# A change to a kernel

A Trainium2 kernel in Tile for eight cores. Each change is traced through the code before it is run; then its result is given, and at the end why.

## The inputs

From the reference program:

~~~python
kernel_name = 'mk_macaron_d1_jaxref_r8_aa2826'
_drawn_inputs = setup_float32
def setup_float32(seed: int=0):
    np.random.seed(seed)
    _w = jnp.asarray
    def _L0_attn_setup():
        import jax, jax.numpy as jnp
        import numpy as np
        from math import sqrt
        ROPE_BASE = 6000.0
        def _rope_tables(seq_len, rope_dim, dtype):
            inv_freq = 1.0 / ROPE_BASE ** (jnp.arange(0, rope_dim, 2, dtype=jnp.float32) / rope_dim)
            t = jnp.arange(seq_len, dtype=jnp.float32)
            freqs = jnp.outer(t, inv_freq)
            emb = jnp.concatenate([freqs, freqs], axis=-1)
            return (jnp.cos(emb).astype(dtype), jnp.sin(emb).astype(dtype))
        def _rotate_half(x):
            x1, x2 = jnp.split(x, 2, axis=-1)
            return jnp.concatenate([-x2, x1], axis=-1)
        key = jax.random.key(0)
        k1, k2, k3 = jax.random.split(key, 3)
        B, S, D = (2, 256, 128)
        H, DK = (16, 64)
        x = jax.random.normal(k1, (B, S, D), dtype=jnp.float32)
        W_qkv = jax.random.normal(k2, (3, H, DK, D), dtype=jnp.float32) * 0.02
        W_o = jax.random.normal(k3, (D, H * DK), dtype=jnp.float32) * 0.02
        return {'x': x, 'W_qkv': W_qkv, 'W_o': W_o}
    _L0_attn_in = _L0_attn_setup()
    def _L0_ffn_setup():
        import jax, jax.numpy as jnp
        import numpy as np
        B, S, D, H, DOUT, E, K = (4, 256, 128, 128, 128, 8, 2)
        key = jax.random.key(0)
        k1, k2, k3, k4 = jax.random.split(key, 4)
        x = jax.random.normal(k1, (B, S, D), dtype=jnp.float32)
        Wr = jax.random.normal(k2, (D, E), dtype=jnp.float32) * 0.02
        Wi = jax.random.normal(k3, (E, D, H), dtype=jnp.float32) * 0.02
        Wo = jax.random.normal(k4, (E, H, DOUT), dtype=jnp.float32) * 0.02
        return {'x': x, 'Wr': Wr, 'Wi': Wi, 'Wo': Wo}
    _L0_ffn_in = _L0_ffn_setup()
    _d = {'L0_attn_x': _L0_attn_in['x'], 'L0_attn_W_qkv': _L0_attn_in['W_qkv'], 'L0_attn_W_o': _L0_attn_in['W_o'], 'L0_ffn_Wr': _L0_ffn_in['Wr'], 'L0_ffn_Wi': _L0_ffn_in['Wi'], 'L0_ffn_Wo': _L0_ffn_in['Wo']}
    _x0 = _d['L0_attn_x']
    _d['L0_attn_x'] = jax.random.normal(jax.random.fold_in(jax.random.key(0), 1), (16, 512, 128), dtype=_x0.dtype)
    del _x0
    return _d
def setup_float32(seed=0):
    import zlib
    import numpy as np
    out = dict(_drawn_inputs(seed))
    spreads = {}
    factors = {'L0_attn_W_qkv': 3.395,
     'L0_attn_W_o': 3.444,
     'L0_ffn_Wr': 5.525,
     'L0_ffn_Wi': 4.832,
     'L0_ffn_Wo': 4.82}
    for name, (base, spread) in spreads.items():
        noise = np.random.default_rng([zlib.crc32(name.encode()), seed]).standard_normal(out[name].shape)
        drawn = base * np.exp(spread * noise) if base else spread * noise
        out[name] = jnp.asarray(drawn.astype(out[name].dtype))
    for name, factor in factors.items():
        out[name] = (out[name] * factor).astype(out[name].dtype)
    return out
def setup_inputs():
    return {k: jnp.asarray(v).astype(jnp.bfloat16) for k, v in setup_float32(0).items()}
~~~

## The kernel

This version passes the check below. Parts that the changes do not touch are left out, as marked.

~~~python
import ml_dtypes
import numpy as np
import concourse.bass as bass
import concourse.tile as tile
from concourse import mybir
BF = mybir.dt.bfloat16
F32 = mybir.dt.float32
ACTF = mybir.ActivationFunctionType
ALU = mybir.AluOpType
AX = mybir.AxisListType
S = 512
D = 128
H = 16
DK = 64
E = 8
B = 2
NU = 4
UT = 256
ROPE_BASE = 6000.0
HP = {'OMq', 'OT', 'LTx', 'OM', 'OTq', 'LTs'}
W = (9,1,1,1,1,8,2,3)
SAFE = 1.0e-25
ENG = mybir.EngineType
KEEP = (1,0,0,0)
KEEPQ = (0, 0)
def input_shard_spec():
    return {"L0_attn_x": (("core_a", "core_b", "hbm"), None, None)}
def _rope_table():
    rope_dim = DK // 2
# ... lines 30 to 32 left out
    emb = np.concatenate([freqs, freqs], axis=-1)
    cos, sin = np.cos(emb).T, np.sin(emb).T.copy()
    sin[: rope_dim // 2] *= -1.0
    cos4, sin4 = np.tile(cos, (4, 1)), np.tile(sin, (4, 1))
    tab = np.zeros((128, 2, 2, UT), ml_dtypes.bfloat16)
    for hf in range(2):
        tab[:, hf, 0] = cos4[:, hf * UT : (hf + 1) * UT]
        tab[:, hf, 1] = sin4[:, hf * UT : (hf + 1) * UT]
    return tab.reshape(128, 4 * UT)
class K:
    def __init__(self, tc, ins, outs):
        self.tc, self.nc, self.ins, self.out = tc, tc.nc, ins, outs[0]
    def run(self):
        tc, nc = self.tc, self.nc
        nc.scalar.preload_act_table_set("natural_log_exp_and_others")
        with (
            tc.sbuf_pool(name="per", bufs=1) as per,
            tc.sbuf_pool(name="wk", bufs=2) as wk,
            tc.tile_pool(name="dr", bufs=1, space=bass.MemoryType.DRAM) as dr,
            tc.psum_pool(name="ps", bufs=2) as ps,
        ):
            self.per, self.wk, self.ps, self.dr = per, wk, ps, dr
            every = per.tile([128, NU, 8, 2 * D], BF, name="every")
            self.every = every
            self.flags = per.tile([128, 8, 1], F32, name="flags")
            with tc.collective(
                replica_groups=[list(range(8))],
                shared_outs=[every[:], self.flags[:]],
                sems=NU + 2,
            ) as cc:
                self.cc = cc
                self.loads()
                self.prologue()
                sched = self.schedule()
                n = 0
                while n < 40:
                    k = 2 if n < 12 else 1
                    if k == 2:
                        self.Aquad(n // 8, n % 8)
                    elif n < 24:
                        self.Apair(n // 8, n % 8)
                    else:
                        self.Aq(n // 8 - 3, n % 8)
                    for i in range(n, n + k):
                        for f, *a in sched.get(i, []):
                            if f.__name__ in HP:
                                with tc.high_priority():
                                    f(*a)
                            else:
                                f(*a)
                    n += k
                self.flushA()
                self.guard()
                with tc.high_priority():
                    self.OTq(1, 1)
                    self.OMq(1)
                    self.F2h(7, 1)
                    c = self.ctx["F2", 7]
                    self.ffn_router(c)
                self.products(self.ctx["F2", 4], 1, big=True, act=8)
                self.ffn_sum(self.ctx["F2", 4], 0, 2, "o")
                self.send(2)
                self.products(self.ctx["F2", 6], 0, big=True, act=8)
                self.ffn_sum(self.ctx["F2", 6], 0, 1, "o")
                self.sendq(0)
                with tc.high_priority():
                    self.products(c, 0, big=False, act=0)
                    self.ffn_sum(c, 0, 1)
                    self.sendq(1)
                for u in range(3):
                    cc.wait_inc(cc.sems[u], 16, acquire=[every[:, u]])
                for t in range(2):
                    cc.wait_inc(cc.sems[3 + t], 16, acquire=[every[:, 3, :, t * D : (t + 1) * D]])
            self.store()
            self.fallback()
    def store(self):
        nc = self.nc
        for u in range(NU):
            b, hf = u // 2, u % 2
            for t in range(2):
                dst = self.out.rearrange("(r b) (h t p) d -> b h t p r d", b=B, h=2, t=2)[b, hf, t]
                nc.sync.dma_start(out=dst, in_=self.every[:, u, :, t * D : (t + 1) * D])
    def guard(self):
        nc, wk = self.nc, self.wk
        rcs = self.rcs[:].rearrange("p u m a b -> p (u m a b)")
        chk = wk.tile([128, 128], F32, name="chk", bufs=1)
        ok = wk.tile([128, 1], F32, name="ok", bufs=1)
        self.okc = wk.tile([128, 1], F32, name="okc", bufs=1)
        ones = self.per.tile([128, 128], F32, name="ones")
        nc.gpsimd.memset(ones[:], 1.0)
        nc.vector.tensor_scalar(chk[:], rcs, SAFE, None, ALU.is_ge)
        nc.vector.scalar_tensor_tensor(chk[:], rcs, 1.0 / SAFE, chk[:], ALU.is_le, ALU.mult)
        nc.vector.tensor_reduce(ok[:], chk[:], axis=AX.X, op=ALU.min)
        p = self.ps.tile([128, 1], F32, name="ok_p", tag="o", bufs=2)
        nc.tensor.matmul(p[:], ones[:], ok[:], start=True, stop=True)
        nc.vector.tensor_copy(self.okc[:], p[:])
        self.cc.remote_dma_broadcast_einops(
            self.flags[:], self.okc[:], remote_sem=self.cc.sems[NU + 1], repeat="R p f -> S p R f"
        )
        self.cc.wait_inc(self.cc.sems[NU + 1], 16, acquire=[self.flags[:]])
        tot = wk.tile([128, 1], F32, name="tot", bufs=1)
        nc.vector.reduce_sum(tot[:], self.flags[:].rearrange("p r o -> p (r o)"), axis=AX.X)
        self.toti = wk.tile([128, 1], mybir.dt.int32, name="toti", bufs=1)
        nc.vector.tensor_copy(self.toti[:], tot[:])
    def fallback(self):
        nc, tc = self.nc, self.tc
        n_ok = nc.values_load(self.toti[0:1, 0:1], min_val=0, max_val=1024)
        with tc.If(n_ok < 1024):
            for u in range(NU):
                self.LTs(u)
                self.LTx(u)
                for g in range(4):
                    self.QKa(u, g)
                    self.QKn(u, g)
                if u % 2 == 1:
                    for v in (u - 1, u):
                        self.ats[v] = self.wk.tile([128, 2, H, DK], BF, name="at", bufs=3)
                        for h in range(H):
                            for qt in range(2):
                                self.attend(v, h, qt)
                        for k in range(4):
                            self.OT(v, k)
                        self.OM(v)
            with tc.collective(
                replica_groups=[list(range(8))], shared_outs=[self.every[:]], sems=NU
            ) as cc:
                self.cc = cc
                for u in range(NU):
                    self.F2h(2 * u, 2)
                    c = self.ctx["F2", 2 * u]
                    self.ffn_router(c)
                    for t in range(2):
                        self.products(c, t, big=False)
                    self.ffn_sum(c, 0, 2)
                    self.send(u)
                for u in range(NU):
                    cc.wait_inc(cc.sems[u], 16, acquire=[self.every[:, u]])
            self.store()
    def attend(self, u, h, qt):
        nc, wk = self.nc, self.wk
        b, nk = u // 2, 2 * (u % 2) + qt + 1
        i, j = h // 4, (h % 4) * 32
        s = self.s_ps([128, 4, 128], name="f_p")
        for kt in range(nk):
            for src in (self.rot, self.nop):
                nc.tensor.matmul(
                    s[:, kt],
                    src[u][j : j + 32, i, 0, qt * 128 : qt * 128 + 128],
# ... lines 181 to 185 left out
        sf = wk.tile([128, 4, 128], F32, name="sf", tag="yprod1", bufs=2)
        nc.scalar.activation(sf[:, 0:nk], s[:, 0:nk], ACTF.Copy, scale=0.125)
        nc.gpsimd.affine_select(
            sf[:, nk - 1], sf[:, nk - 1], [[-1, 128]], ALU.is_ge, -3.0e38, base=0, channel_multiplier=1
        )
        mx = wk.tile([128, 1], F32, name="fmx", bufs=2)
        nc.vector.tensor_reduce(
            mx[:], sf[:, 0:nk].rearrange("p a b -> p (a b)"), axis=AX.X, op=ALU.max
        )
        nc.vector.tensor_scalar(mx[:], mx[:], -1.0, None, ALU.mult)
        pe = wk.tile([128, 4, 128], BF, name="pe", tag="yprod2", bufs=8)
        nc.scalar.activation(pe[:, 0:nk], sf[:, 0:nk], ACTF.Exp, bias=mx[:])
        tp = self.w_ps([128, 4, 128], BF, name="ft_p")
        for kt in range(nk):
            nc.tensor.transpose(tp[:, kt], pe[:, kt], self.ident[:])
        pT = wk.tile([128, 4, 128], BF, name="pT", tag="yprod2", bufs=8)
        nc.vector.tensor_copy(pT[:, 0:nk], tp[:, 0:nk])
        o = self.ps.tile([128, DK + 1], F32, name="fo_p", tag="o", bufs=2)
        for kt in range(nk):
            nc.tensor.matmul(
                o[:], pT[:, kt], self.V[2 * b + kt // 2][:, kt % 2, h], start=kt == 0, stop=kt == nk - 1
            )
        rc = wk.tile([128, 1], F32, name="frc", bufs=2)
        nc.vector.reciprocal(rc[:], o[:, DK : DK + 1])
        nc.vector.tensor_scalar(self.ats[u][:, qt, h], o[:, 0:DK], rc[:], None, ALU.mult)
    def prologue(self):
        self.ctx = {}
        with self.tc.manual_schedule(engines={ENG.PE, ENG.Activation, ENG.DVE}):
            self.head()
    def head(self):
        nc, wk = self.nc, self.wk
        self.warm(W[0])
        xin = self.x[:].rearrange("p b t d -> p (b t) d")
        xTb = self.per.tile([128, 8, D], BF, name="xTb1")
        g = self.per.tile([128, 8, E], F32, name="g8")
        st = wk.tile([128, 8, 6], F32, name="bnst")
        mv = wk.tile([128, 8, 2], F32, name="bnmv")
        rs = self.per.tile([128, 8], F32, name="rs8")
        c = dict(nt=8, xin=xin, xTb=xTb, g=g, prods={}, xo=[x[:] for x in self.x1])
        self.ctx["F1"] = c
        cb = [None, None]
        def xt(b):
            p = self.w_ps([128, 4, D], BF, name="xT_p")
            for t in range(4 * b, 4 * b + 4):
                nc.tensor.transpose(p[:, t - 4 * b], xin[:, t], self.ident[:])
                nc.vector.bn_stats(st[:, t], xin[:, t])
            nc.scalar.copy(xTb[:, 4 * b : 4 * b + 4], p[:])
            for t in range(4 * b, 4 * b + 4):
                nc.vector.bn_aggr(mv[:, t], st[:, t])
        def logits(b):
            lp = self.ps.tile([128, 4, E], F32, name="lg_p", tag="o", bufs=2)
            for t in range(4 * b, 4 * b + 4):
                nc.tensor.matmul(lp[:, t - 4 * b], xTb[:, t], self.wrh[:], start=True, stop=False)
                nc.tensor.matmul(lp[:, t - 4 * b], xTb[:, t], self.wrl[:], start=False, stop=True)
            r = rs[:, 4 * b : 4 * b + 4]
            nc.scalar.activation(r, mv[:, 4 * b : 4 * b + 4, 1], ACTF.Ln, bias=self.eps[:])
            nc.scalar.activation(r, r, ACTF.Exp, scale=-0.5)
            lg = wk.tile([128, 4, E], F32, name="lg4")
            nc.vector.tensor_copy(lg[:], lp[:])
            cb[b] = dict(nt=4, lg=lg, rs=r, gout=g[:, 4 * b : 4 * b + 4])
        xt(0)
        self.weights_router()
        self.warm(W[1])
        logits(0)
        p = self.s_ps([128, E, D], name="wiT_p")
        wiT = self.per.tile([128, E, D], BF, name="wiT")
        for e in range(E):
            nc.tensor.matmul(p[:, e], self.wi[:, e], self.cent[:], start=True, stop=True)
        nc.scalar.copy(wiT[:, 0:4], p[:, 0:4])
        nc.scalar.copy(wiT[:, 4:8], p[:, 4:8])
        self.ffn_router(cb[0])
        xt(1)
        self.warm(W[2])
        self.wall = self.per.tile([128, E, D], BF, name="wall")
        q = self.s_ps([128, E, D], name="wall_p")
        for e in range(E):
            nc.tensor.matmul(q[:, e], wiT[:, e], self.wo[:, e], start=True, stop=True)
        nc.scalar.copy(self.wall[:, 0:4], q[:, 0:4])
        nc.scalar.copy(self.wall[:, 4:8], q[:, 4:8])
        self.warm(W[3])
        wq0 = self.transpose8(self.wq_raw[0], "wq_p")
        self.products(c, 0, big=True)
        self.products(c, 1, big=True, act=4)
        self.weights_qk(0, wq0)
        self.weights_qk(1)
        logits(1)
        self.warm(W[4])
        self.ffn_sum(c, 0, 2)
        self.warm(W[5])
        self.LTs(0)
        self.LTx(0)
        self.warm(W[6])
        self.QKa(0, 0, big=True)
        self.QKn(0, 0)
        self.weights_v()
        self.warm(W[7])
        self.ffn_router(cb[1])
        self.VV(0, 0)
        self.VV(0, 1)
    def schedule(self):
        QKa, QKn, V, relay = self.QKa, self.QKn, self.VV, self.relayout
        OT, OM, LTs, LTx = self.OT, self.OM, self.LTs, self.LTx
        c1 = self.ctx["F1"]
        d = {}
        def at(n, *steps):
            d.setdefault(n, []).extend(steps)
        def qk(u, g):
            QKa(u, g)
            QKn(u, g)
        def f1g(t):
            self.gated(c1, t)
            self.gated(c1, t + 1)
        def f1s1(t):
            self.ffn_sum(c1, t, 2)
        def f1s(t):
            self.ffn_sum2(c1, t, 2)
        def f2r(t0):
            self.ffn_router(self.ctx["F2", t0])
        def f2p(t0, t, act=0):
            self.products(self.ctx["F2", t0], t, big=False, act=act)
        def f2s(t0, t, n=2):
            self.ffn_sum(self.ctx["F2", t0], t, n)
        send, sendq = self.send, self.sendq
        F2h = self.F2h
        def f1p():
            self.products(c1, 2, big=False)
            self.products(c1, 3, big=False, act=4)
        at(0, (f1p,), (qk, 0, 1), (qk, 0, 2), (f1s1, 2), (LTs, 1), (self.bcast_gates, c1, 4))
        at(1, (qk, 0, 3), (LTx, 1))
# ... lines 315 to 325 left out
        at(12, (qk, 3, 0), (OT, 0, 0), (OT, 0, 1))
        at(13, (qk, 3, 1), (relay, 3, 0), (V, 3, 0))
        at(14, (qk, 3, 2), (V, 3, 1), (OT, 0, 2), (OT, 0, 3))
        at(15, (qk, 3, 3), (relay, 3, 1), (OM, 0))
        at(17, (OT, 1, 0), (OT, 1, 1))
        at(18, (OT, 1, 2), (OT, 1, 3), (OM, 1))
        at(19, (F2h, 0, 4))
        at(20, (f2r, 0))
        at(21, (f2p, 0, 0, 4))
        at(22, (f2p, 0, 1, 4))
        at(23, (f2s, 0, 0), (f2p, 0, 2, 4))
        at(24, (send, 0), (OT, 2, 0), (OT, 2, 1))
        at(25, (OT, 2, 2), (OT, 2, 3), (f2p, 0, 3, 4))
        at(26, (OM, 2))
        at(27, (f2s, 0, 2), (send, 1))
        at(32, (self.OTq, 0, 0))
        at(33, (self.OTq, 0, 1), (self.OMq, 0))
        at(34, (F2h, 4, 2))
        at(35, (f2r, 4))
        at(35, (F2h, 6, 1))
        at(36, (f2r, 6))
        at(36, (f2p, 4, 0))
        at(38, (self.OTq, 1, 0))
        return d
    def F2h(self, t0, nt):
        nc, wk = self.nc, self.wk
        xin = self.x2a[:, t0 : t0 + nt]
        p = self.w_ps([128, nt, D], name="xTf_p")
        for t in range(nt):
            nc.tensor.transpose(p[:, t], xin[:, t], self.identf[:])
        xTb = wk.tile([128, 4, D], BF, name="xTb")
        xTf = wk.tile([128, 4, D], F32, name="xTf")
        nc.scalar.copy(xTf[:, 0:nt], p[:])
        if nt == 1:
            nc.vector.tensor_copy(xTb[:, 0:nt], p[:])
        else:
            nc.gpsimd.tensor_copy(xTb[:, 0:nt], xTf[:, 0:nt])
        lp = self.w_ps([128, nt, E], name="lg_p")
        for t in range(nt):
            nc.tensor.matmul(lp[:, t], xTf[:, t], self.wrf[:], start=True, stop=True)
        mv, rs = self.stats([xin[:, t] for t in range(nt)], nt)
        lg = wk.tile([128, nt, E], F32, name=f"lg{nt}")
        nc.vector.tensor_copy(lg[:], lp[:])
        self.ctx["F2", t0] = dict(nt=nt, xin=xin, xTb=xTb, lg=lg, prods={}, rs=rs, t0=t0)
    def w_ps(self, shape, dt=F32, name="w"):
        return self.ps.tile(shape, dt, name=name, tag="w", bufs=2)
    def s_ps(self, shape, dt=F32, name="sb"):
        return self.ps.tile(shape, dt, name=name, tag="s", bufs=2)
    def loads(self):
        nc, per, ins = self.nc, self.per, self.ins
        self.x = per.tile([128, B, 4, D], BF, name="x")
        xin = ins["L0_attn_x"].rearrange("b (t p) d -> p b t d", p=128)
        nc.sync.dma_start(out=self.x[:, 0], in_=xin[:, 0])
        self.wr = per.tile([128, E], BF, name="wr")
        nc.sync.dma_start(out=self.wr[:], in_=ins["L0_ffn_Wr"][:, :])
        nc.sync.dma_start(out=self.x[:, 1], in_=xin[:, 1])
        self.wi = per.tile([128, E, D], BF, name="wi")
        nc.scalar.dma_start(out=self.wi[:], in_=ins["L0_ffn_Wi"].rearrange("e d h -> d e h"))
        self.wo = per.tile([128, E, D], BF, name="wo")
        nc.scalar.dma_start(out=self.wo[:], in_=ins["L0_ffn_Wo"].rearrange("e h d -> h e d"))
        self.wq_raw = [self.wk.tile([128, 8, D], BF, name="wq_raw", tag="xg", bufs=4) for _ in range(3)]
        wq = ins["L0_attn_W_qkv"].rearrange("q h (pl j) d -> (h pl) q j d", j=8)
        for q in range(2):
            nc.sync.dma_start(out=self.wq_raw[q][:], in_=wq[:, q])
        tab = nc.inline_tensor(_rope_table(), "rope_c")
        self.tab = per.tile([128, 2, 2, UT], BF, name="tab")
        nc.sync.dma_start(out=self.tab[:].rearrange("p a b c -> p (a b c)"), in_=tab[:, :])
        nc.sync.dma_start(out=self.wq_raw[2][:], in_=wq[:, 2])
        self.wout_raw = per.tile([128, 8, D], BF, name="wout_raw")
        nc.sync.dma_start(
            out=self.wout_raw[:], in_=ins["L0_attn_W_o"].rearrange("d (c k) -> d c k", c=8)
        )
        self.identf = per.tile([128, 128], F32, name="identf")
        nc.gpsimd.memset(self.identf[:], 1.0)
        nc.gpsimd.affine_select(
            self.identf[:], self.identf[:], [[1, 128]], ALU.is_equal, 0.0, base=0, channel_multiplier=-1
        )
        self.zero = per.tile([128, 512], BF, name="zero")
        nc.vector.memset(self.zero[:], 0.0)
        self.wm = self.ps.tile([128, 512], F32, name="warm_p", tag="o", bufs=2)
        self.ident = per.tile([128, 128], BF, name="ident")
        nc.vector.tensor_copy(self.ident[:], self.identf[:])
        self.cent = per.tile([128, 128], BF, name="cent")
        nc.vector.tensor_scalar(self.cent[:], self.identf[:], 1.0 / 128.0, None, ALU.subtract)
        self.x1 = [per.tile([128, 2, D], F32, name=f"x1_{u}") for u in range(NU)]
        self.x2a = per.tile([128, 2 * NU, D], F32, name="x2a")
        self.x2 = [self.x2a[:, 2 * u : 2 * u + 2] for u in range(NU)]
        self.resa = per.tile([128, 2 * NU, D], BF, name="resa")
        self.rcs = per.tile([128, NU, 8, 2, 2], F32, name="rcs")
        self.eps = per.tile([128, 1], F32, name="eps")
        nc.vector.memset(self.eps[:], 1e-5)
        self.rep = per.tile([128, 8, 8], F32, name="rep")
        nc.gpsimd.memset(self.rep[:], 3.0e38)
        self.rot, self.nop = {}, {}
        self.F = [per.tile([128, 8, 2, UT], BF, name=f"F{u}") for u in range(NU)]
        self.Z = [
            [self.dr.tile([2, 128, 2, 2 * UT], BF, name=f"Z{u}_{k}") for k in range(2)]
            for u in range(NU)
        ]
        self.V = [per.tile([128, 2, H, DK + 1], BF, name=f"V{u}") for u in range(NU)]
        for u in range(NU):
            nc.gpsimd.memset(self.V[u][:, :, :, DK : DK + 1], 1.0)
        self.xT, self.xh, self.ats, self.aT, self.res, self.pend = {}, {}, {}, {}, {}, []
        self.prevA = None
    def warm(self, n):
        for _ in range(n):
            self.nc.tensor.matmul(
                self.wm[:], self.zero[:, 0:128], self.zero[:], start=True, stop=True
            )
    def transpose8(self, src3, name):
        p = self.w_ps([128, 8, 128], BF, name=name)
        for i in range(8):
            self.nc.tensor.transpose(p[:, i], src3[:, i], self.ident[:])
        return p
    def weights_router(self):
        nc, per = self.nc, self.per
        p = self.w_ps([128, E], name="wr_p")
        nc.tensor.matmul(p[:], self.cent[:], self.wr[:], start=True, stop=True)
        self.wrf = per.tile([128, E], F32, name="wrf")
        nc.vector.tensor_copy(self.wrf[:], p[:])
        self.wrh = per.tile([128, E], BF, name="wrh")
        nc.vector.tensor_copy(self.wrh[:], self.wrf[:])
        self.wrl = per.tile([128, E], BF, name="wrl")
        nc.vector.tensor_tensor(self.wrl[:], self.wrf[:], self.wrh[:], ALU.subtract)
    def weights_qk(self, q, p=None):
        nc, per = self.nc, self.per
# ... lines 452 to 455 left out
        w = per.tile([128, 2, H * 32], BF, name=f"wQ{q}")
        pv = p[:].rearrange("d j (h z l) -> d z j h l", z=2, l=4)
        for z in range(2):
            nc.scalar.copy(w[:, z].rearrange("d (h l j) -> d j h l", j=8, l=4), pv[:, z])
        wP = per.tile([128, H, 2, 16], BF, name=f"wP{q}")
        wv = w[:, 0].rearrange("d (h z k) -> d h z k", h=H, z=2)
        for z in range(2):
            nc.gpsimd.tensor_copy(wP[:, :, z], wv[:, :, 1 - z])
        self.wQ.append(w)
        self.wP.append(wP)
    def weights_v(self):
        p = self.transpose8(self.wq_raw[2], "wv_p")
        self.wV = self.per.tile([128, H * DK], BF, name="wV")
        self.nc.scalar.copy(self.wV[:].rearrange("d (p j) -> d j p", j=8), p[:])
    def weights_o(self):
        p = self.transpose8(self.wout_raw, "wout_p")
        self.wOT = self.per.tile([128, 8, D], BF, name="wOT")
        self.nc.scalar.copy(self.wOT[:], p[:])
    def stats(self, xt, nt):
        nc, wk = self.nc, self.wk
        st = wk.tile([128, 8, 6], F32, name="bnst")
        mv = wk.tile([128, 8, 2], F32, name="bnmv")
        rs = wk.tile([128, 8], F32, name="rs", bufs=4)
        for t in range(nt):
            nc.vector.bn_stats(st[:, t], xt[t])
        for t in range(nt):
            nc.vector.bn_aggr(mv[:, t], st[:, t])
        nc.scalar.activation(rs[:, 0:nt], mv[:, 0:nt, 1], ACTF.Ln, bias=self.eps[:])
        nc.scalar.activation(rs[:, 0:nt], rs[:, 0:nt], ACTF.Exp, scale=-0.5)
        return mv, rs
    def ffn_router(self, c):
        nc, wk = self.nc, self.wk
        nt, lg, rs = c["nt"], c["lg"], c["rs"]
        mx = wk.tile([128, nt, 8], F32, name=f"mx{nt}")
        for t in range(nt):
            nc.vector.max(mx[:, t], lg[:, t])
        ex = wk.tile([128, nt, E], F32, name=f"ex{nt}")
        nc.vector.tensor_tensor(
            ex[:], lg[:], mx[:, :, 0:1].to_broadcast([128, nt, E]), ALU.subtract
        )
        nc.vector.tensor_tensor(
            ex[:], ex[:], rs[:, 0:nt].unsqueeze(2).to_broadcast([128, nt, E]), ALU.mult
        )
        nc.scalar.activation(ex[:], ex[:], ACTF.Exp)
        nc.vector.tensor_copy(self.rep[:, 0:nt, 0:2], mx[:, :, 0:2])
        lr = wk.tile([128, nt, E], F32, name=f"lr{nt}")
        for t in range(nt):
            nc.vector.match_replace(lr[:, t], self.rep[:, t], lg[:, t], -3.0e38)
        g = c.get("gout")
        if g is None:
            c["g"] = g = wk.tile([128, nt, E], F32, name=f"g{nt}")[:]
        nc.vector.tensor_tensor(g, lg[:], lr[:], ALU.not_equal)
        nc.vector.tensor_tensor(g, g, ex[:], ALU.mult)
        sm = wk.tile([128, nt], F32, name=f"sm{nt}")
        nc.vector.reduce_sum(sm[:], ex[:], axis=AX.X)
        nc.vector.reciprocal(sm[:], sm[:])
        nc.vector.scalar_tensor_tensor(sm[:], sm[:], 0.5, rs[:, 0:nt], ALU.mult, ALU.mult)
        nc.vector.tensor_tensor(
            g, g, sm[:].unsqueeze(2).to_broadcast([128, nt, E]), ALU.mult
        )
    def products(self, c, t, big, act=0):
        nc, wk = self.nc, self.wk
        g, xTb = c["g"], c["xTb"]
        nq = 1 if big else 2
        ne = E // nq
        outp = []
        for q in range(nq):
            y = self.s_ps([128, E, D], name="yb_p") if big else self.w_ps([128, 4, D], name="y_p")
            for z in range(ne // 4):
                e0 = q * 4 + z * 4
                nc.tensor.matmul(
                    y[:, z * 4 : z * 4 + 4].rearrange("p e d -> p (e d)"),
                    xTb[:, t],
                    self.wall[:, e0 : e0 + 4].rearrange("p e d -> p (e d)"),
                    start=True,
                    stop=True,
                )
            pr = wk.tile([128, ne, D], BF, name="yprod%d" % nq, tag="yprod%d" % nq, bufs=2 if nq == 1 else 8)
            na = act if nq == 1 else min(4, max(0, act - 4 * (1 - q)))
            for e in range(ne - na, ne):
                nc.scalar.activation(
                    pr[:, e], y[:, e], ACTF.Copy, scale=g[:, t, q * ne + e : q * ne + e + 1]
                )
            if na < ne:
                nc.vector.tensor_tensor(
                    pr[:, 0 : ne - na],
                    y[:, 0 : ne - na],
                    g[:, t, q * ne : q * ne + ne - na].unsqueeze(2).to_broadcast([128, ne - na, D]),
                    ALU.mult,
                )
            outp += [pr[:, e] for e in range(ne)]
        c["prods"][t] = outp
    def ffn_out(self, c, t0, n, o):
        if "xo" in c:
            dst = c["xo"][t0 // 2][:, 0:n]
        else:
            dst = self.resa[:, c["t0"] + t0 : c["t0"] + t0 + n]
        self.nc.vector.tensor_tensor(dst, c["xin"][:, t0 : t0 + n], o[:], ALU.add)
    def ffn_sum(self, c, t0, n, tag="w"):
        nc = self.nc
        o = self.ps.tile([128, n, D], F32, name="ffo_p", tag=tag, bufs=2)
        for t in range(n):
            for e in range(E):
                nc.tensor.matmul(
                    o[:, t], self.ident[:], c["prods"][t0 + t][e], start=e == 0, stop=e == E - 1
                )
        self.ffn_out(c, t0, n, o)
    def bcast_gates(self, c, t0=0):
        nc, wk = self.nc, self.wk
        nt = c["nt"]
        p = self.w_ps([nt * E, 128], name="gT_p")
        nc.tensor.transpose(p[:], c["g"][:].rearrange("p t e -> p (t e)"), self.identf[:])
        gT = wk.tile([nt * E, 128], BF, name=f"gT{nt}")
        nc.scalar.copy(gT[:], p[:])
        gd = self.dr.tile([nt * E, 128], BF, name="gd%d" % self.nc.next_id())
        nc.sync.dma_start(out=gd[:], in_=gT[:])
        c["gb"] = {}
        for t in range(t0, nt, 2):
            gb = wk.tile([128, 2 * E, 128], BF, name="gb")
            nc.sync.dma_start(
                out=gb[:].rearrange("p a b -> p (a b)"),
                in_=gd[t * E : (t + 2) * E]
                .rearrange("a b -> (a b)")
                .unsqueeze(0)
                .to_broadcast([128, 2 * E * 128]),
            )
            c["gb"][t] = gb[:, 0:E]
            c["gb"][t + 1] = gb[:, E : 2 * E]
    def gated(self, c, t):
        nc, wk = self.nc, self.wk
        xg = wk.tile([128, E, 128], BF, name="xg", tag="xg", bufs=4)
        nc.vector.tensor_tensor(
            xg[:],
            c["xTb"][:, t].unsqueeze(1).to_broadcast([128, E, 128]),
            c["gb"][t],
            ALU.mult,
        )
        c["prods"][t] = xg
    def ffn_sum2(self, c, t0, n):
        nc = self.nc
        o = self.w_ps([128, n, D], name="ffo_p")
        for t in range(n):
            for e in range(E):
                nc.tensor.matmul(
                    o[:, t], c["prods"][t0 + t][:, e], self.wall[:, e], start=e == 0, stop=e == E - 1
                )
        self.ffn_out(c, t0, n, o)
    def LTs(self, u):
        nc, wk = self.nc, self.wk
        xt = [self.x1[u][:, t] for t in range(2)]
        mv, rs = self.stats(xt, 2)
        xh = wk.tile([128, 2, D], BF, name="xhb")
        for t in range(2):
            eng = nc.vector
            eng.tensor_scalar(
                xh[:, t], xt[t], mv[:, t, 0:1], rs[:, t : t + 1], ALU.subtract, ALU.mult
            )
        self.xh[u] = xh
    def LTx(self, u):
        nc, wk = self.nc, self.wk
        xh = self.xh[u]
        p = self.w_ps([128, UT], BF, name="xbT_p")
        for t in range(2):
            nc.tensor.transpose(p[:, t * 128 : t * 128 + 128], xh[:, t], self.ident[:])
        self.xT[u] = wk.tile([128, UT], BF, name="xbT")
        nc.scalar.copy(self.xT[u][:], p[:])
    def QKa(self, u, i, big=False):
        nc, wk = self.nc, self.wk
        xT = self.xT[u]
        if i == 0:
            self.rot[u] = wk.tile([128, 4, 2, UT], BF, name="rot", bufs=3)
            self.nop[u] = wk.tile([128, 4, 2, UT], BF, name="nop", bufs=3)
        pr = wk.tile([128, 2, 2, UT], BF, name="qkprod", bufs=3)
        if big:
            rb = self.s_ps([128, 2, 2, UT], name="qrb_p")
        for q in range(2):
            r = rb[:, q] if big else self.w_ps([128, 2, UT], name="qr_p")
            nc.tensor.matmul(r[:, 0], self.wQ[q][:, 0, i * 128 : i * 128 + 128], xT[:], start=True, stop=True)
            nc.tensor.matmul(
                r[:, 1],
                self.wP[q][:, i * 4 : i * 4 + 4].rearrange("p a z b -> p (a z b)"),
                xT[:],
                start=True,
                stop=True,
            )
# ... lines 641 to 648 left out
    def QKn(self, u, i):
        n = self.w_ps([128, 2, UT], name="qn_p")
        for q in range(2):
            self.nc.tensor.matmul(
                n[:, q], self.wQ[q][:, 1, i * 128 : i * 128 + 128], self.xT[u][:], start=True, stop=True
            )
        self.nc.scalar.copy(self.nop[u][:, i], n[:])
    def relayout(self, u, k):
        nc = self.nc
        z = self.Z[u][k]
        for rn, src in enumerate((self.rot[u], self.nop[u])):
            nc.sync.dma_start(
                out=z[:, :, rn].rearrange("g w c -> w g c"),
                in_=src[:, 2 * k : 2 * k + 2].rearrange("w g q c -> w g (q c)"),
            )
        nc.sync.dma_start(
            out=self.F[u][:, 4 * k : 4 * k + 4].rearrange("w m q c -> w m (q c)"),
            in_=z[:].rearrange("g (j w) r c -> (w r) (g j) c", j=2),
        )
    def VV(self, u, t):
        nc = self.nc
        for q in range(2):
            v = self.w_ps([128, 8, DK], name="v_p")
            nc.tensor.matmul(
                v[:].rearrange("p a b -> p (a b)"),
                self.xT[u][:, t * 128 : t * 128 + 128],
                self.wV[:, q * 512 : q * 512 + 512],
                start=True,
                stop=True,
            )
            nc.scalar.copy(self.V[u][:, t, q * 8 : q * 8 + 8, 0:DK], v[:])
    def blocks(self, u):
        b, hf = u // 2, u % 2
        if u not in self.ats:
            self.ats[u] = self.wk.tile([128, 2, H, DK], BF, name="at", bufs=3)
        out = []
        if hf == 1:
            out.append([(2 * b, 0, 0, 256, 0), (2 * b, 1, 0, 256, 256)])
        out.append([(u, 0, 0, 256, 0), (u, 1, 128, 128, 256)])
        return out
    def expS(self, s, blk):
        w = blk[-1][3] + blk[-1][4]
        pt = self.wk.tile([128, 2, 512], BF, name="pt", bufs=6)
        self.nc.scalar.activation(pt[:, :, 0:w], s[:, :, 0:w], ACTF.Exp, scale=0.125)
        return pt
    def mask(self, pt):
        dg = pt[:].rearrange("p a (c k) -> p a c k", c=2)[:, :, :, 0:128]
        self.nc.gpsimd.affine_select(
            dg, dg, [[0, 2], [0, 2], [1, 128]], ALU.is_ge, 0.0, base=0, channel_multiplier=-1
        )
# ... lines 699 to 723 left out
    def Aq(self, qt, m):
# ... lines 725 to 740 left out
        pt = self.wk.tile([128, 2, 512], BF, name="pt", bufs=6)
# ... lines 742 to 748 left out
    def flushq(self, m, pt, qt):
        nc, nk = self.nc, 3 + qt
        ob = self.ps.tile([128, 512], F32, name="o_p", tag="o", bufs=2)
        o = ob[:, 0 : 2 * (DK + 1)].rearrange("p (a c) -> p a c", a=2)
        for _ in range(KEEPQ[qt]):
            self.chained(True, ob[:], self.zero[:, 0:128], self.zero[:], start=True, stop=True)
        for a in range(2):
            for kt in range(nk):
                self.chained(True,
                    o[:, a],
                    pt[:, a, kt * 128 : kt * 128 + 128],
                    self.V[2 + kt // 2][:, kt % 2, 2 * m + a],
                    start=kt == 0,
                    stop=kt == nk - 1,
                )
        rc = self.rcs[:, 3, m, qt]
        nc.vector.reciprocal(rc, o[:, :, DK])
        nc.vector.tensor_tensor(
            self.ats[3][:, qt, 2 * m : 2 * m + 2, :],
            o[:, :, 0:DK],
            rc.unsqueeze(2).to_broadcast([128, 2, DK]),
            ALU.mult,
        )
    def Apair(self, u, m):
# ... lines 773 to 789 left out
        self.pend.append((u, m, pts))
    def flushA(self, keep=0):
        while len(self.pend) > keep:
            p = self.pend.pop(0)
            if len(p) == 4:
                self.flushq(*p[1:])
            else:
                self.flush1(*p)
    def chained(self, on, *args, **kw):
        ins = self.nc.tensor.matmul(*args, **kw)
        if on:
            if self.prevA is not None:
                self.tc.add_manual_dep(
                    ins.ins,
                    self.prevA.name,
                    mybir.DependencyInfo(mybir.DependencyClass.NoSync, mybir.DependencyReason.DATA),
                    reason="attention order",
                )
            self.prevA = ins.ins
    def flush1(self, u, m, pts):
        nc, wk, ps = self.nc, self.wk, self.ps
        b, hf = u // 2, u % 2
        ob = ps.tile([128, 512], F32, name="o_p", tag="o", bufs=2)
        o = ob[:, 0 : 4 * (DK + 1)].rearrange("p (a b c) -> p a b c", a=2, b=2)
        for _ in range(KEEP[u]):
# ... lines 815 to 836 left out
    def OT(self, u, g):
        nc = self.nc
        at = self.ats[u]
        if g == 0:
            self.aT[u] = self.wk.tile([128, 8, UT], BF, name="aT")
# ... lines 842 to 854 left out
    def OTq(self, t, g):
        nc = self.nc
        at = self.ats[3]
        if t == 0 and g == 0:
            self.aT[3] = self.wk.tile([128, 8, UT], BF, name="aT")
        p = self.w_ps([128, 4, 128], BF, name="aT_p")
        for c in range(4):
            m = g * 4 + c
            nc.tensor.transpose(
                p[:, c], at[:, t, 2 * m : 2 * m + 2].rearrange("p a k -> p (a k)"), self.ident[:]
            )
        nc.vector.tensor_copy(self.aT[3][:, g * 4 : g * 4 + 4, t * 128 : t * 128 + 128], p[:])
    def OMq(self, t):
        nc, aT = self.nc, self.aT[3]
        o = self.w_ps([128, D], name="wo_p")
        for c in range(8):
            nc.tensor.matmul(
                o[:], aT[:, c, t * 128 : t * 128 + 128], self.wOT[:, c], start=c == 0, stop=c == 7
            )
        nc.vector.tensor_tensor(self.x2[3][:, t], self.x1[3][:, t], o[:], ALU.add)
    def OM(self, u):
        nc, aT = self.nc, self.aT[u]
        o = self.w_ps([128, 2, D], name="wo_p")
        for t in range(2):
            for c in range(8):
                nc.tensor.matmul(
                    o[:, t], aT[:, c, t * 128 : t * 128 + 128], self.wOT[:, c], start=c == 0, stop=c == 7
                )
        nc.vector.tensor_tensor(self.x2[u], self.x1[u][:], o[:], ALU.add)
    def sendq(self, t):
        self.cc.remote_dma_broadcast_einops(
            self.every[:, 3, :, t * D : (t + 1) * D],
            self.resa[:, 6 + t],
            remote_sem=self.cc.sems[3 + t],
            repeat="R p f -> S p R f",
        )
    def send(self, u):
        self.cc.remote_dma_broadcast_einops(
            self.every[:, u],
            self.resa[:, 2 * u : 2 * u + 2].rearrange("p t d -> p (t d)"),
            remote_sem=self.cc.sems[u],
            repeat="R p f -> S p R f",
        )
def kernel(tc: tile.TileContext, ins: dict, outs: list) -> None:
    K(tc, ins, outs).run()
~~~

## The check

Each version is built for the chip and then run in the instruction-level simulator with its race detector on. The run must end, and the outputs must be finite and agree with the reference within bounds. A version can fail by a data race, a semaphore race, a deadlock, NaN or inf, wrong values, a read of memory that it has not written, or a refusal by the build. The simulator fills memory that was never written with NaN and refuses most reads of bytes that still belong to an earlier tile. Tile gives a tile its slot at its first write; tiles of one tag take their slots in the order in which the code first writes them, while other ready work may be reordered; a deadlock over slots is found when the kernel is built.

## Change 1, to the kernel above

~~~diff
--- before.py
+++ after.py
@@ -81,30 +81,13 @@
                             else:
                                 f(*a)
                     n += k
-                self.flushA()
-                self.guard()
-                with tc.high_priority():
-                    self.OTq(1, 1)
-                    self.OMq(1)
-                    self.F2h(7, 1)
-                    c = self.ctx["F2", 7]
-                    self.ffn_router(c)
-                self.products(self.ctx["F2", 4], 1, big=True, act=8)
-                self.ffn_sum(self.ctx["F2", 4], 0, 2, "o")
-                self.send(2)
-                self.products(self.ctx["F2", 6], 0, big=True, act=8)
-                self.ffn_sum(self.ctx["F2", 6], 0, 1, "o")
-                self.sendq(0)
-                with tc.high_priority():
-                    self.products(c, 0, big=False, act=0)
-                    self.ffn_sum(c, 0, 1)
-                    self.sendq(1)
+                with tc.manual_schedule(engines={ENG.PE, ENG.Activation, ENG.DVE}):
+                    self.tail()
                 for u in range(3):
                     cc.wait_inc(cc.sems[u], 16, acquire=[every[:, u]])
                 for t in range(2):
                     cc.wait_inc(cc.sems[3 + t], 16, acquire=[every[:, 3, :, t * D : (t + 1) * D]])
-            self.store()
-            self.fallback()
+            self.fallback(self.store())
     def store(self):
         nc = self.nc
         for u in range(NU):
@@ -118,25 +101,133 @@
         chk = wk.tile([128, 128], F32, name="chk", bufs=1)
         ok = wk.tile([128, 1], F32, name="ok", bufs=1)
         self.okc = wk.tile([128, 1], F32, name="okc", bufs=1)
-        ones = self.per.tile([128, 128], F32, name="ones")
-        nc.gpsimd.memset(ones[:], 1.0)
         nc.vector.tensor_scalar(chk[:], rcs, SAFE, None, ALU.is_ge)
         nc.vector.scalar_tensor_tensor(chk[:], rcs, 1.0 / SAFE, chk[:], ALU.is_le, ALU.mult)
         nc.vector.tensor_reduce(ok[:], chk[:], axis=AX.X, op=ALU.min)
         p = self.ps.tile([128, 1], F32, name="ok_p", tag="o", bufs=2)
-        nc.tensor.matmul(p[:], ones[:], ok[:], start=True, stop=True)
+        nc.tensor.matmul(p[:], self.ones[:], ok[:], start=True, stop=True)
         nc.vector.tensor_copy(self.okc[:], p[:])
         self.cc.remote_dma_broadcast_einops(
             self.flags[:], self.okc[:], remote_sem=self.cc.sems[NU + 1], repeat="R p f -> S p R f"
         )
+    def guard_sum(self):
+        nc, wk = self.nc, self.wk
         self.cc.wait_inc(self.cc.sems[NU + 1], 16, acquire=[self.flags[:]])
         tot = wk.tile([128, 1], F32, name="tot", bufs=1)
         nc.vector.reduce_sum(tot[:], self.flags[:].rearrange("p r o -> p (r o)"), axis=AX.X)
         self.toti = wk.tile([128, 1], mybir.dt.int32, name="toti", bufs=1)
         nc.vector.tensor_copy(self.toti[:], tot[:])
-    def fallback(self):
+    def ymm(self, c, t):
+        nc = self.nc
+        y = self.s_ps([128, E, D], name="yb_p")
+        for z in range(2):
+            nc.tensor.matmul(
+                y[:, z * 4 : z * 4 + 4].rearrange("p e d -> p (e d)"),
+                c["xTb"][:, t],
+                self.wall[:, z * 4 : z * 4 + 4].rearrange("p e d -> p (e d)"),
+                start=True,
+                stop=True,
+            )
+        pr = self.wk.tile([128, E, D], BF, name="yprod", tag="xg", bufs=4)
+        c["prods"][t] = [pr[:, e] for e in range(E)]
+        return c, t, y
+    def gate(self, job, e0, e1):
+        c, t, y = job
+        for e in range(e0, e1):
+            self.nc.scalar.activation(
+                c["prods"][t][e], y[:, e], ACTF.Copy, scale=c["g"][:, t, e : e + 1]
+            )
+    def tail(self):
+        nc, wk = self.nc, self.wk
+        c4, c6 = self.ctx["F2", 4], self.ctx["F2", 6]
+        last = [self.pend.pop(0) for _ in range(2)]
+        self.flushq(*last[0][1:])
+        j4 = self.ymm(c4, 0)
+        self.flushq(*last[1][1:])
+        j5 = self.ymm(c4, 1)
+        self.gate(j4, 0, 8)
+        self.OTq(1, 1)
+        self.OMq(1)
+        xin = self.x2a[:, 7:8]
+        p = self.w_ps([128, 1, D], name="xTf_p")
+        nc.tensor.transpose(p[:, 0], xin[:, 0], self.identf[:])
+        st = wk.tile([128, 6], F32, name="bnst7", bufs=1)
+        mv = wk.tile([128, 2], F32, name="bnmv7", bufs=1)
+        rs = wk.tile([128, 8], F32, name="rs", bufs=4)
+        nc.vector.bn_stats(st[:], xin[:, 0])
+        nc.vector.bn_aggr(mv[:], st[:])
+        self.gate(j5, 0, 4)
+        xTf = wk.tile([128, 4, D], F32, name="xTf")
+        xTb = wk.tile([128, 4, D], BF, name="xTb")
+        nc.scalar.copy(xTf[:, 0:1], p[:])
+        nc.scalar.activation(rs[:, 0:1], mv[:, 1:2], ACTF.Ln, bias=self.eps[:])
+        nc.vector.tensor_copy(xTb[:, 0:1], p[:])
+        lp = self.w_ps([128, 1, E], name="lg_p")
+        nc.tensor.matmul(lp[:, 0], xTf[:, 0], self.wrf[:], start=True, stop=True)
+        self.gate(j5, 4, 5)
+        nc.scalar.activation(rs[:, 0:1], rs[:, 0:1], ACTF.Exp, scale=-0.5)
+        self.gate(j5, 5, 8)
+        c = dict(nt=1, xin=xin, xTb=xTb, prods={}, rs=rs, t0=7)
+        ys = []
+        for q in range(2):
+            y = self.w_ps([128, 4, D], name="y_p")
+            nc.tensor.matmul(
+                y[:].rearrange("p e d -> p (e d)"),
+                xTb[:, 0],
+                self.wall[:, 4 * q : 4 * q + 4].rearrange("p e d -> p (e d)"),
+                start=True,
+                stop=True,
+            )
+            ys.append(y)
+        mx = wk.tile([128, 8], F32, name="mx7", bufs=1)
+        self.guard()
+        lg = wk.tile([128, E], F32, name="lg7", bufs=1)
+        nc.vector.tensor_copy(lg[:], lp[:, 0])
+        nc.vector.max(mx[:], lg[:])
+        ex = wk.tile([128, E], F32, name="ex7", bufs=1)
+        sm = wk.tile([128, 1], F32, name="sm7", bufs=1)
+        nc.vector.tensor_scalar(ex[:], lg[:], mx[:, 0:1], rs[:, 0:1], ALU.subtract, ALU.mult)
+        nc.scalar.activation(ex[:], ex[:], ACTF.Exp, accum_out=sm[:])
+        nc.vector.tensor_copy(self.rep[:, 0, 0:2], mx[:, 0:2])
+        g = wk.tile([128, E], F32, name="g7", bufs=1)
+        nc.vector.match_replace(g[:], self.rep[:, 0], lg[:], -3.0e38)
+        nc.vector.tensor_tensor(g[:], lg[:], g[:], ALU.not_equal)
+        j6 = self.ymm(c6, 0)
+        self.gate(j6, 0, 8)
+        nc.vector.tensor_tensor(g[:], g[:], ex[:], ALU.mult)
+        nc.vector.reciprocal(sm[:], sm[:])
+        nc.vector.scalar_tensor_tensor(sm[:], sm[:], 0.5, rs[:, 0:1], ALU.mult, ALU.mult)
+        nc.vector.tensor_tensor(g[:], g[:], sm[:].to_broadcast([128, E]), ALU.mult)
+        self.ffn_sum(c4, 0, 2, "o")
+        self.send(2)
+        prods = []
+        for q in range(2):
+            pr = wk.tile([128, 4, D], BF, name="yprod2", tag="yprod2", bufs=8)
+            nc.vector.tensor_tensor(
+                pr[:],
+                ys[q][:],
+                g[:, 4 * q : 4 * q + 4].unsqueeze(2).to_broadcast([128, 4, D]),
+                ALU.mult,
+            )
+            prods += [pr[:, e] for e in range(4)]
+        c["prods"][0] = prods
+        self.ffn_sum(c6, 0, 1, "o")
+        self.sendq(0)
+        self.ffn_sum(c, 0, 1)
+        self.sendq(1)
+        self.guard_sum()
+    def store(self):
+        nc = self.nc
+        for u in range(NU):
+            b, hf = u // 2, u % 2
+            for t in range(2):
+                dst = self.out.rearrange("(r b) (h t p) d -> b h t p r d", b=B, h=2, t=2)[b, hf, t]
+                ins = nc.sync.dma_start(out=dst, in_=self.every[:, u, :, t * D : (t + 1) * D])
+        return ins
+    def fallback(self, last):
         nc, tc = self.nc, self.tc
-        n_ok = nc.values_load(self.toti[0:1, 0:1], min_val=0, max_val=1024)
+        with tc.issue_after(last.ins):
+            n_ok = nc.values_load(self.toti[0:1, 0:1], min_val=0, max_val=1024)
         with tc.If(n_ok < 1024):
             for u in range(NU):
                 self.LTs(u)
@@ -344,7 +435,6 @@
         at(35, (f2r, 4))
         at(35, (F2h, 6, 1))
         at(36, (f2r, 6))
-        at(36, (f2p, 4, 0))
         at(38, (self.OTq, 1, 0))
         return d
     def F2h(self, t0, nt):
@@ -397,6 +487,8 @@
         )
         self.identf = per.tile([128, 128], F32, name="identf")
         nc.gpsimd.memset(self.identf[:], 1.0)
+        self.ones = per.tile([128, 128], F32, name="ones")
+        nc.gpsimd.memset(self.ones[:], 1.0)
         nc.gpsimd.affine_select(
             self.identf[:], self.identf[:], [[1, 128]], ALU.is_equal, 0.0, base=0, channel_multiplier=-1
         )
@@ -531,7 +623,7 @@
                     stop=True,
                 )
             pr = wk.tile([128, ne, D], BF, name="yprod%d" % nq, tag="yprod%d" % nq, bufs=2 if nq == 1 else 8)
-            na = act if nq == 1 else min(4, max(0, act - 4 * (1 - q)))
+            na = ne if (nq == 2 and q == 1 and act) else (act if nq == 1 else 0)
             for e in range(ne - na, ne):
                 nc.scalar.activation(
                     pr[:, e], y[:, e], ACTF.Copy, scale=g[:, t, q * ne + e : q * ne + e + 1]
~~~

### Trace

1. Hunks in order.
 - `run`: the tail sequence (flush, guard, last router, products, sums, sends) becomes `self.tail()` under `manual_schedule` on PE, Activation and DVE. `fallback` receives `store()`'s result.
 - `guard`: uses `self.ones`; its wait and sum move to `guard_sum`.
 - New `ymm` (tag "s", then an SBUF tile on tag "xg"), `gate` (ScalarE) and `tail` (tags "w", "o", "s", "xg", "rs", "xTf", "xTb", "yprod2", and new single-buffer names).
 - `store` returns its last DMA; `fallback` wraps the `values_load` in `issue_after`.
 - `schedule`: `(f2p, 4, 0)` at 36 goes away.
 - `loads`: creates and memsets `ones`.
 - `products`: a new `na` formula.

2. `products` by hand. The remaining callers with two halves pass act=4 or act=0. With act=4 the old formula gave q=0: max(0, 4-4)=0, and q=1: min(4, 4)=4. The new one gives 0 and `ne`=4. With act=0 both give 0 and 0. Calls with `big=True` keep `na = act`. The values are identical.

3. `ones`: the memset is in `loads`, on GpSimd over SBUF, and `guard` reads it on PE long afterwards. Tile derives that dependency from the tile access. The bytes are written under the name that is read.

4. `rep` and operand legality. `rep[:, 0, 0:2]` is rewritten by DVE before `match_replace`, as in `ffn_router`. `tensor_scalar` takes two [128,1] F32 pointer scalars, `mx[:, 0:1]` and `rs[:, 0:1]`; the Trainium skill asks that two pointer scalars share a dtype, and both are F32. `accum_out=sm` sums exp over the 8 experts, matching `reduce_sum` over `ex`. The gate is mask × ex × 0.5 × rs / sum, the formula of `ffn_router`. The values agree.

5. Do the products of `c4` and `c6` keep their data? `ymm` allocates `yprod` with 8·128·2 = 2 KiB per partition on "xg", bufs=4, the same shape as `xg`. Three are taken (j4, j5, j6). `gate` fills all eight columns of j4 (0–8), of j5 (0–4, 4–5, 5–8) and of j6 (0–8) before `ffn_sum` reads them. The removed `(f2p, 4, 0)` is replaced by j4. No column is left unwritten.

6. `pend`: the tail pops exactly two entries and indexes `[1:]`. The body of `Aq`, which appends and flushes, is left out, so the number pending cannot be formed; no verdict rests on it.

7. Slots of tag "s" (two slots). j4 and j5 take both, and j6's first write needs j4's eight gates done. Those ScalarE instructions stand early in `tail`, before anything that needs j6. Closed by `self.gate(j4, 0, 8)` preceding `self.ymm(c6, 0)`.

8. Slots of tag "o" (two slots). Order of first writes: ob of the first flush, ob of the second, `ok_p`, ffn sum of c4, ffn sum of c6. The readers of the two `ob` tiles are `reciprocal` and `tensor_tensor` inside `flushq`, ahead on DVE. `ok_p` is freed by the `okc` copy. No cycle appears among these alone.

9. Slots of tag "w" (two slots). Order of first writes inside `tail`: `aT_p` (OTq), `wo_p` (OMq), `xTf_p`, `lp`, `y_p` for q=0, `y_p` for q=1, and the last `ffo_p`.
 - `aT_p` is freed by the copy into `aT[3]`; `wo_p` by the add into `x2[3]`.
 - `xTf_p` is the third, in a freed slot; its readers are `nc.scalar.copy(xTf...)` and `nc.vector.tensor_copy(xTb...)`.
 - `lp` is the fourth. At this point the two slots hold `xTf_p` and `lp`.
 - `y_p` q=0 takes the slot of `xTf_p`; its matmul needs `xTb` in any case.
 - `y_p` q=1 needs another slot. `y_p` q=0 is live until the DVE product near the end of `tail`, so the only slot that can come free is that of `lp`.

10. Who frees `lp`? Its only reader is `nc.vector.tensor_copy(lg[:], lp[:, 0])`. That line stands after `self.guard()`. Question: can DVE reach it before PE has run the second `y_p` matmul?

11. PE's order under `manual_schedule`, from the code: `lp` matmul, `y_p` q=0 matmul, `y_p` q=1 matmul, then, inside `guard`, `nc.tensor.matmul(p[:], self.ones[:], ok[:], ...)`. DVE's order: `xTb` copy, then in `guard` the two `chk` instructions, the `ok` reduction, `nc.vector.tensor_copy(self.okc[:], p[:])`, and only then the `lg` copy.

12. The waits:
 - PE's `y_p` q=1 matmul waits for the release of `lp`, that is for the `lg` copy on DVE.
 - The `lg` copy is behind the `okc` copy in DVE's order; the Trainium skill gives VectorE's queue as strict FIFO.
 - The `okc` copy reads `ok_p`, so it waits for `guard`'s matmul.
 - That matmul is behind the `y_p` q=1 matmul in PE's order; matmuls start and complete in program order by the Trainium skill.
 This is a closed cycle: `y_p` q=1 → `lg` copy → `okc` copy → guard matmul → `y_p` q=1.

13. Could another way out exist? Earlier "w" tiles cannot lend a slot, as the tag has `bufs=2`. `y_p` q=0 cannot go first: its product needs `g`, which needs `lg`, behind the same copy. `ok_p` is on tag "o", so it does not itself compete for "w", yet its place in PE's stream is what binds. The scheduler may not lift the guard matmul over `y_p` q=1, since the block names PE and DVE as engines whose order is manual. In the version before, `F2h(7, 1)` copied `lg` out of `lp` before `products` asked for further "w" tiles, and that order was free for the scheduler.

14. Remaining places. `guard_sum` waits on `sems[NU + 1]`, 16, acquiring `flags`, before `reduce_sum`; the send in `guard` uses the same semaphore, and no other send does. `issue_after(last.ins)` only queues the load of `toti` behind the final store on an engine that the last store uses. `send(2)`, `sendq(0)` and `sendq(1)` follow their `ffn_out` writes into `resa` columns 4–5, 6 and 7 (`t0=7` for the last). Nothing here fails earlier.

15. Weighing. The arithmetic, operands, `ones` and semaphores hold; the pending count cannot be checked. The slot cycle over "w" does not depend on timing: with both engine orders fixed it is met on every schedule, and a deadlock over slots is found when the kernel is built. The forecast is a deadlock in `tail`, between the second `y_p` matmul and the `lg` copy behind `guard`.

Verdict before the run: it deadlocks (chance of passing: 4 in 100).

### Result

The version deadlocked.

~~~text
concourse.bass_interp.DeadlockException: Deadlock detected!
Tile y_p_2242 (needed by I-2243, InstMatmult from kernel.py::174) is waiting for a slot of tag 'w' of pool 'ps' (bufs=2); all of that tag's slots are held by lg_p_2233, y_p_2240.
If the tiles on a line above must be live at the same time, raise bufs= for their tag or give some of them another tag.
Core 0, ins I-2252, InstMatmult from kernel.py::108 deadlocked waiting for instruction I-2243, InstMatmult from kernel.py::174 to start in instruction I-2252
Core 0, ins I-2253, InstTensorCopy from kernel.py::109 deadlocked waiting for instruction I-2252, InstMatmult from kernel.py::108 to complete in instruction I-2253
Core 0, ins I-2254, InstRemoteDMABroadcastHostgenTriggerAnt from kernel.py::110 deadlocked waiting for instruction I-2253, InstTensorCopy from kernel.py::109 to complete in instruction I-2254
Core 0, ins I-2256, InstTensorCopy from kernel.py::185 deadlocked waiting for instruction I-2253, InstTensorCopy from kernel.py::109 to start in instruction I-2256
Core 0, ins I-2257, InstMax from kernel.py::186 deadlocked waiting for instruction I-2256, InstTensorCopy from kernel.py::185 to complete in instruction I-2257
Core 0, ins I-2260, InstTensorScalarPtr from kernel.py::189 deadlocked waiting for instruction I-2257, InstMax from kernel.py::186 to complete in instruction I-2260
Core 0, ins I-2260, InstTensorScalarPtr from kernel.py::189 deadlocked waiting for instruction I-2256, InstTensorCopy from kernel.py::185 to complete in instruction I-2260
Core 0, ins I-2261, InstActivation from kernel.py::190 deadlocked waiting for instruction I-2260, InstTensorScalarPtr from kernel.py::189 to complete in instruction I-2261
Core 0, ins I-2262, InstTensorCopy from kernel.py::191 deadlocked waiting for instruction I-2257, InstMax from kernel.py::186 to complete in instruction I-2262
Core 0, ins I-2262, InstTensorCopy from kernels/tile_own_7bf7df54a
~~~

## Trying a fix

Steps 9 to 12 found it: `y_p_2242`, wanted by I-2243, is the second `y_p`, with `lg_p_2233` and `y_p_2240` holding tag 'w'. I-2256, the `lg` copy, stands behind I-2253, the `okc` copy. A repair must put that copy ahead of `guard` on DVE.

~~~diff
--- before.py
+++ after.py
@@ -181,7 +181,7 @@
             ys.append(y)
         mx = wk.tile([128, 8], F32, name="mx7", bufs=1)
-        self.guard()
         lg = wk.tile([128, E], F32, name="lg7", bufs=1)
         nc.vector.tensor_copy(lg[:], lp[:, 0])
+        self.guard()
         nc.vector.max(mx[:], lg[:])
         ex = wk.tile([128, E], F32, name="ex7", bufs=1)
~~~

The `lg` copy now needs only the `lp` matmul, which PE issues before both `y_p` matmuls, so it frees a 'w' slot and `guard` can follow. The closing `ffo_p` finds both `y_p` tiles released by the two DVE products. The `xTb` of `tail` can take the slot of `c4`, read before it. The left-out part of `Aq`, on which the two pending entries rest, and any fault past the deadlock remain the risk, a modest one. Chance of passing: 88 in 100.

The patched version passed the check.

The run confirms that moving the `lg` copy ahead of `guard` is enough; it does not test the two cautions on the `xTb` of `tail` and on `Aq` apart, and it was not on a chip. The patch cures the fault. On DVE the first `chk` instruction now stands behind a copy that waits for the `lp` matmul. By the code, writing the second `y_p` matmul after `guard` would also break the cycle, though no run tried it. So a repair did not have to put the `lg` copy ahead of `guard`, as the text before the run says; that is one way among others.

## Why change 1 failed

A tile keeps its slot until its last access is done, here a read, and under `manual_schedule` a reader on an engine that the block lists runs only where the code writes it on that engine. That both slots were held comes from the message, the fixed order from the block's `engines`. Before the change `guard` was written ahead of `F2h(7, 1)`, the `lg` copy was written ahead of the `products` call that asks for the next "w" tiles, and no `manual_schedule` fixed the order of these instructions.

On a chip. The build stops while the instructions are being ordered, so no program exists and nothing reaches a chip.

The trace in hindsight. The forecast of a deadlock was right; steps 9 to 12 decided it and hold.

Step 8 holds as well: tag "o" has no cycle of its own, and the patched version leaves its tiles as they were. Step 13 rightly ruled out the first `y_p` as the one to lend its slot.

Step 6 left open how many entries are pending, since that rests on the left-out body of `Aq`. The patched version keeps the two pops in `tail` and passes, so that doubt is settled for this check. The `na` formula of step 2 and the three `yprod` tiles of step 5 also stand in the patched version.

To carry over. When a block is put under `manual_schedule`, list the live tiles of each tag, in PSUM or SBUF, in written order, and check that the reader freeing a slot does not stand, on its engine, behind work that needs, directly or through other engines, the instruction waiting for that slot or a later one of the same engine.
